# A change to a kernel

A Trainium2 kernel in raw Bass. Each change is traced through the code before it is run; then its result is given, and at the end why.

## The inputs

From the reference program:

~~~python
kernel_name = 'mk_decoder_preln_d1_seqx_r8_2ffd64'
~~~

The reference program's inputs, by name, type and shape:

~~~text
x: float32 [8, 256, 128]
ctx_1024: float32 [8, 512, 128]
L0_attn_Wq: float32 [128, 128]
L0_attn_Wk: float32 [128, 128]
L0_attn_Wv: float32 [128, 128]
L0_attn_bias_table: float32 [255, 16]
L0_attn_ln_gamma: float32 [128]
L0_attn_ln_beta: float32 [128]
L0_xattn_ln_m_g: float32 [128]
L0_xattn_ln_m_b: float32 [128]
L0_xattn_ln_l_g: float32 [128]
L0_xattn_ln_l_b: float32 [128]
L0_xattn_Wq: float32 [128, 1024]
L0_xattn_Wkv: float32 [128, 2048]
L0_xattn_Wout: float32 [1024, 128]
L0_ffn_Wg: float32 [8, 128]
L0_ffn_W1: float32 [8, 128, 512]
L0_ffn_W2: float32 [8, 256, 128]
~~~

## The kernel

This version passes the check below. Parts that the changes do not touch are left out, as marked.

~~~python
from contextlib import ExitStack
import concourse.bass as bass
import concourse.mybir as mybir
from concourse.alu_op_type import AluOpType as ALU
F32 = mybir.dt.float32
F32R = mybir.dt.float32r
U32 = mybir.dt.uint32
ACT = mybir.ActivationFunctionType
AX = mybir.AxisListType
P = 128
B, S, E = 8, 256, 128
C = 512
H = 16
D_SELF = E // H
D_CROSS = 64
EPS = 1e-5
QT = S // P
NT = B * QT
KC = C // P
L = C + S
KT = L // P
HALF = L // 2
PAIRS = H // 2
G = H // 4
N_EXP, TOP, I_FF = 8, 2, 256
N_TOK = B * S
CAP = int(N_TOK * TOP * 1.25 / N_EXP)
def wait(engine, sem, value):
# ... lines 29 to 35 stand in the diff
            return es.enter_context(nc.sbuf_tensor(name, shape, dt))
        def sem(name):
            return es.enter_context(nc.semaphore(name))
        x_all = sb("x_all", [P, NT, E])
        o_all = sb("o_all", [P, NT, E])
        xnT_all = sb("xnT_all", [P, N_TOK])
        ident = sb("ident", [P, P])
# ... lines 43 to 46 left out
        score = es.enter_context(nc.psum_tensor("score", [P, 2, 1024], F32))
        tr_a = es.enter_context(nc.psum_tensor("tr_a", [P, 512], F32))
        tr_b = es.enter_context(nc.psum_tensor("tr_b", [P, 512], F32))
        av = es.enter_context(nc.psum_tensor("av", [P, 512], F32))
        misc = es.enter_context(nc.psum_tensor("misc", [P, 512], F32))
        with ExitStack() as attentions:
# ... lines 53 to 66 stand in the diff
            rsum = at("rsum", [P, 4, 4])
            rinv = at("rinv", [P, 4, 4])
            probs = at("probs", [P, 4, 4 * S])
            probsT = at("probsT", [P, 2, 2 * KT * S])
            avT = at("avT", [P, 2, S])
            prepare(nc, es, sb, sem, locals())
            self_attention(nc, sb, sem, locals())
            latents(nc, sb, sem, locals())
# ... lines 75 to 83 stand in the diff
        ctx_sb = v["probs"][:].rearrange("p u (t e) -> p (u t) e", e=E)
        xn = v["o_all"]
        kv_full = tmp("kv_full", [P, 2, C])
# ... lines 87 to 127 stand in the diff
                pool.wait_ge(rstd_ready, 2 * k + 1)
                pool.tensor_tensor(rstd[:, 0:n, :], rstd[:, 0:n, :], half_neg[:, 0:n, :], ALU.pow).then_inc(rstd_ready, 1)
        @block.vector
        def _(dve):
            count = [0]
            def link(ins, hold):
                count[0] += 1
                ins.then_inc(vec, 1)
# ... lines 136 to 145 stand in the diff
            for t in range(NT):
                last = dve.bn_aggr(mv[:, t, :], stats[:, t, :])
                if t < NT - 1:
                    link(last, False)
            last.then_inc(var_ready, 1)
            dve.wait_ge(rstd_ready, 2)
# ... lines 152 to 157 stand in the diff
            for t in range(B * KC):
                last = dve.bn_aggr(mv[:, t, :], stats[:, t, :])
                if t < B * KC - 1:
                    link(last, False)
            last.then_inc(var_ready, 1)
            dve.wait_ge(rstd_ready, 4)
            for t in range(B * KC):
                dve.tensor_scalar(ctx_sb[:, t, :], ctx_sb[:, t, :], mv[:, t, 0:1], rstd[:, t, :],
                                  ALU.subtract, ALU.mult).then_inc(ctx_normed, 1)
# ... lines 167 to 177 stand in the diff
        @block.tensor
        def _(pe):
            pe.wait_ge(wc_loaded, 32)
            for h in range(H):
                r = slice(64 * (h % 2), 64 * (h % 2) + 64)
                at = (h % 2) * 512 + (h // 2) % 4 * P
# ... lines 184 to 186 left out
            pe.wait_ge(consts, 4)
            for k in range(NT // 4):
                if k >= 2:
                    pe.wait_ge(xt_free, k - 1)
                pe.wait_ge(x_normed, 4 * k + 4)
# ... lines 192 to 197 stand in the diff
                    pe.wait_ge(tr_free, b - 1)
                pe.wait_ge(ctx_normed, KC * (b + 1))
                for k in range(KC):
                    m = pe.transpose(bank[:, k * P:(k + 1) * P], ctx_sb[:, b * KC + k, :], ident[:])
                m.then_inc(tr_done, 1)
        @block.scalar
        def _(act):
            act.dma_start(wq_c_sb[:], v["wq_c"]).then_inc(wc_loaded, 16)
# ... lines 206 to 216 stand in the diff
                act.wait_ge(mt_done, k + 1)
                act.activation(mt_all[:, 0, 8 * k:8 * k + 8, :].rearrange("p (h o) e -> p o h e", o=2),
                               score[:, k, :].rearrange("p (o h e) -> p o h e", o=2, e=E), ACT.Copy,
                               scale=D_CROSS ** -0.5).then_inc(mt_hi, 1)
# ... lines 221 to 227 stand in the diff
                act.wait_ge(tr_done, b + 1)
                if b >= 2:
                    act.wait_ge(kv_lo, b - 1)
                act.activation(kv_full[:, b % 2, :], bank[:], ACT.Identity, scale=gb_cols[:, 0:1],
                               bias=gb_cols[:, 1:2]).then_inc(tr_free, 1)
# ... lines 233 to 285 stand in the diff
                        at = half * 512 + k * P
                        m = pe.transpose(bank[:, k * P:(k + 1) * P], probs[:, u % 4, at:at + P], ident[:])
                    m.then_inc(tr_done, 1)
            def attend(b, g):
                n = G * b + g
# ... lines 291 to 372 stand in the diff
                act.wait_ge(tr_done, 2 * n + 1)
                wait(act, av_done, G * b + g - 1)
                act.activation(probsT[:, g % 2, 0:4 * S].rearrange("p (k q) -> p k q", k=4)[:, :, qt * P:(qt + 1) * P],
# ... lines 376 to 441 stand in the diff
                dve.wait_ge(qk_done, U * b + u + 1)
                dve.tensor_reduce(nmax[:, u % 4, :], score[:, u % 2, :].rearrange("p (j k) -> p j k", j=4),
                                  axis=AX.X, op=ALU.max, negate=True).then_inc(max_done, 1)
            def evacuate_b(b, u):
                n, g, qt = U * b + u, u // QT, u % QT
                dve.wait_ge(tr_done, 2 * n + 2)
# ... lines 448 to 507 stand in the diff
    step(m)
    for t in range(n):
        m = dve.bn_aggr(mv[:, t, :], stats[:, t, :])
    m.then_inc(ready, 1)
def latents(nc, sb, sem, v):
    x_all, o_all, kvT, ident, gb_rows, gb_cols = (v[k] for k in ("x_all", "o_all", "kvT", "ident", "gb_rows", "gb_cols"))
    stats, mv, rstd, half_neg = (v[k] for k in ("stats", "mv", "rstd", "half_neg"))
    banks = (v["misc"], v["av"])
    with ExitStack() as own:
        full = own.enter_context(nc.sbuf_tensor("full", [P, NT // 4, 512], F32))
        step_done, var_ready, rstd_ready, latent_ready, tr_done, tr_free, hi_ready = (
            sem("l_" + n) for n in ("step_done", "var_ready", "rstd_ready", "latent_ready", "tr_done", "tr_free", "hi_ready"))
# ... lines 520 to 578 left out
    x_all, kvT, ident, mt_all, wv_all, wo_all = (v[k] for k in ("x_all", "kvT", "ident", "mt_all", "wv_all", "wo_all"))
    score, tr_a, tr_b, av, misc = (v[k] for k in ("score", "tr_a", "tr_b", "av", "misc"))
    nmax, rsum, rinv, probs, probsT, avT = (v[k] for k in ("nmax", "rsum", "rinv", "probs", "probsT", "avT"))
    IT = B * PAIRS // 2
    ITB = PAIRS // 2
    U = 4
    HI_LO = ((0, 0), (0, 1), (1, 0))
    with ExitStack() as own:
        def tmp(name, shape, dt=F32):
            return own.enter_context(nc.sbuf_tensor(name, shape, dt))
# ... lines 589 to 592 left out
        qk_done, max_done, exp_done, inv_done, p_ready = (sem("c_" + n) for n in ("qk_done", "max_done", "exp_done", "inv_done", "p_ready"))
        tr_done, ta_free, tb_free, av_done, avT_ready = (sem("c_" + n) for n in ("tr_done", "ta_free", "tb_free", "av_done", "avT_ready"))
        misc_full, misc_free, out_added, q_split = (sem("c_" + n) for n in ("misc_full", "misc_free", "out_added", "q_split"))
        weights_staged, tokens_staged, norm_called = (sem("c_" + n) for n in ("weights_staged", "tokens_staged", "norm_called"))
        block = own.enter_context(nc.Block())
        OUT0, Q1, V01, V23, OUT1, V45, Q2 = range(7)
        VALUES = (V01, V23, V45)
        R = 7
        def use(i, k):
            if isinstance(i, int) and i == 0:
                return 1 + (Q1, V01, V23, V45, Q2).index(k)
            return R * i + k - 1
# ... lines 605 to 625 left out
            def transposes(p, u):
                n = U * p + u
                pe.wait_ge(p_ready, n + 1)
                for half, bank, free in ((0, tr_a, ta_free), (1, tr_b, tb_free)):
                    wait(pe, free, n)
                    for k in range(KT // 2):
                        at = half * HALF + k * P
                        m = pe.transpose(bank[:, k * P:(k + 1) * P], probs[:, u % 4, at:at + P], ident[:])
                    m.then_inc(tr_done, 1)
# ... lines 635 to 720 left out
            def exponentials(p, u):
                n = U * p + u
                act.wait_ge(max_done, n + 1)
                if not isinstance(n, int) or n >= 4:
                    act.wait_ge(tr_done, 2 * n - 6)
                act.activation(probs[:, u, 0:L].rearrange("p (a k) -> p a k", a=2),
                               score[:, u % 2, :].rearrange("p (a k) -> p a k", a=2)[:, :, 0:HALF], ACT.Exp,
                               bias=nmax[:, u, 0:1], accum_out=rsum[:, u, 0:1]).then_inc(exp_done, 1)
            def evacuate_a(p, par, u):
                n, h, qt = U * p + u, u // 2, u % 2
                act.wait_ge(tr_done, 2 * n + 1)
                wait(act, av_done, p - 1)
                act.activation(probsT[:, par, KT * h * S:(KT * h + 3) * S].rearrange("p (k q) -> p k q", k=3)[:, :, qt * P:(qt + 1) * P],
                               tr_a[:, 0:HALF].rearrange("p (k q) -> p k q", k=3), ACT.Copy).then_inc(ta_free, 1)
            def evacuate_av(p, par):
                act.wait_ge(av_done, p + 1)
                wait(act, out_added, p - 1)
                act.activation(avT[:, par, :], av[:, 0:S], ACT.Copy).then_inc(avT_ready, 1)
# ... lines 739 to 794 left out
            def maxima(p, u):
                dve.wait_ge(qk_done, U * p + u + 1)
                dve.tensor_reduce(nmax[:, u, 0:1], score[:, u % 2, :].rearrange("p (a k) -> p a k", a=2)[:, :, 0:HALF],
                                  axis=AX.XY, op=ALU.max, negate=True).then_inc(max_done, 1)
            def evacuate_b(p, par, u):
                n, h, qt = U * p + u, u // 2, u % 2
                dve.wait_ge(tr_done, 2 * n + 2)
                wait(dve, av_done, p - 1)
                dve.tensor_copy(probsT[:, par, (KT * h + 3) * S:(KT * h + 6) * S].rearrange("p (k q) -> p k q", k=3)[:, :, qt * P:(qt + 1) * P],
                                tr_b[:, 0:HALF].rearrange("p (k q) -> p k q", k=3)).then_inc(tb_free, 1)
# ... lines 805 to 813 left out
            def add_output(i, n, at):
                dve.wait_ge(misc_full, at + 1)
                wait(dve, out_added, n)
                x = x_all[:, bass.ds((i // ITB) * QT, QT), :]
                dve.tensor_tensor(x, misc[:, 0:S].rearrange("p (t e) -> p t e", t=QT), x, ALU.add).then_inc(out_added, 1)
# ... lines 819 to 860 left out
            def batch(b, first=False):
                if not first:
                    pool.wait_ge(misc_full, use(ITB * b - 1, V45) + 1)
                pool.dma_start(kv[:], kvT[:, :, bass.ds(b, 1), :].rearrange("p a o l -> p a (o l)")).then_inc(tokens_staged, 16)
                for p in range(PAIRS):
                    for u in range(U):
                        divide(PAIRS * b + p, u)
# ... lines 868 to 870 left out
def experts(nc, sb, sem, v):
    x_all, o_all, xnT_all, ident = (v[k] for k in ("x_all", "o_all", "xnT_all", "ident"))
    stats, mv, rstd, half_neg = (v[k] for k in ("stats", "mv", "rstd", "half_neg"))
    misc, av, tr_a, tr_b, score = (v[k] for k in ("misc", "av", "tr_a", "tr_b", "score"))
    TT = N_TOK // 512
    with ExitStack() as own:
        def tmp(name, shape, dt=F32):
            return own.enter_context(nc.sbuf_tensor(name, shape, dt))
# ... lines 879 to 881 left out
        xnT = tmp("xnT_parts", [P, 2, N_TOK], F32R)
        w2_sb = tmp("w2_sb", [P, 2, 2, E])
        hid = tmp("hid", [P, 2, 2, 512])
        before = tmp("before", [P, P])
# ... lines 886 to 899 left out
        step_done, var_ready, rstd_ready, normed, tr_done, tr_free = (
            sem("e_" + n) for n in ("step_done", "var_ready", "rstd_ready", "normed", "tr_done", "tr_free"))
        consts, w1_hi, w1_lo, x_hi, x_lo, logits_done, chosen_ready, places_done, gap_ready, gate_exp, wg_loaded, w_loaded = (
            sem("e_" + n) for n in ("consts", "w1_hi", "w1_lo", "x_hi", "x_lo", "logits_done", "chosen_ready", "places_done", "gap_ready", "gate_exp", "wg_loaded", "w_loaded"))
# ... lines 904 to 1067 left out
        def _(act):
# ... lines 1069 to 1072 left out
            for k in range(NT // 4):
                act.wait_ge(tr_done, k + 1)
                act.activation(xnT_all[:, 512 * k:512 * k + 512], (tr_a, tr_b)[k % 2][:], ACT.Copy).then_inc(tr_free, 1)
            for k in range(NT // 4):
                act.wait_ge(tr_free, k + 1)
                act.activation(xnT[:, 0, 512 * k:512 * k + 512], xnT_all[:, 512 * k:512 * k + 512], ACT.Copy).then_inc(x_hi, 1)
# ... lines 1079 to 1081 left out
            def gelu(n, tt):
                for f in range(2):
                    act.wait_ge(up_done, 2 * n + f + 1)
                    wait(act, down_done, n - 1)
                    act.activation(hid[:, tt % 2, f, :], score[:, f, 0:512], ACT.Gelu).then_inc(gelu_done, 1)
# ... lines 1087 to 1091 left out
_INS = {
    "x_in": lambda a: a["x"].reshape(B * S, E),
    "ctx_in": lambda a: a["ctx_1024"].reshape(B * C, E),
# ... lines 1095 to 1101 stand in the diff
    "wo_c": lambda a: a["L0_xattn_Wout"].reshape(PAIRS, P, E).transpose(1, 0, 2),
    "wg": lambda a: a["L0_ffn_Wg"].T,
    "w1": lambda a: a["L0_ffn_W1"],
    "w2": lambda a: a["L0_ffn_W2"],
}
def kernel(**inputs):
    import numpy as np
    import concourse.bacc as bacc
    from concourse.bass_utils import run_bass_kernel_spmd
    a = {k: np.asarray(x) for k, x in inputs.items()}
# ... lines 1112 to 1117 stand in the diff
    build(nc, out=out, **aps)
    r = run_bass_kernel_spmd(nc, [arrays], core_ids=[0])
    return r.results[0]["out"].reshape(B, S, E)
~~~

## The check

Each version is built for the chip and then run in the instruction-level simulator with its race detector on. The run must end, and the outputs must be finite and agree with the reference within bounds. A version can fail by a data race, a semaphore race, a deadlock, NaN or inf, wrong values, a read of memory that it has not written, or a refusal by the build. The simulator fills memory that was never written with NaN and refuses most reads of bytes that still belong to an earlier tile.

## Change 1, to the kernel above

~~~diff
--- before.py
+++ after.py
@@ -29,7 +29,7 @@
     if isinstance(value, int) and value <= 0:
         return
     engine.wait_ge(sem, value)
-def build(nc, x_in, ctx_in, wq_s, wk_s, wv_s, line_in, ln_rows, ln_cols, wq_c, wk_c, wv_c, wo_c, wg, w1, w2, out):
+def build(nc, x_in, ctx_in, wq_s, wk_s, wv_s, line_in, row_masks, ln_rows, ln_cols, wq_c, wk_c, wv_c, wo_c, wg, w1, w2, out):
     es = ExitStack()
     with es:
         def sb(name, shape, dt=F32):
@@ -53,14 +53,13 @@
             def at(name, shape, dt=F32):
                 return attentions.enter_context(nc.sbuf_tensor(name, shape, dt))
             kvT = at("kvT", [P, 2, B, L], F32R)
-            bias = at("bias", [P, QT, H, S])
             mt_all = at("mt_all", [P, 2, H, E], F32R)
             wv_all = at("wv_all", [P, 2, H * D_CROSS], F32R)
             wo_all = at("wo_all", [P, PAIRS, E])
-            wq_sb = at("wq_sb", [P, E])
-            wk_sb = at("wk_sb", [P, E])
-            wv_sb = at("wv_sb", [P, 4 * P])
-            head_mask = at("head_mask", [P, H])
+            wq_stack = at("wq_stack", [P, G, P])
+            wk_stack = at("wk_stack", [P, G, P])
+            v_all = at("v_all", [P, NT, E])
+            masks = at("masks", [P, 8])
             gb_rows = at("gb_rows", [P, 2, E])
             gb_cols = at("gb_cols", [P, 4])
             nmax = at("nmax", [P, 4, 4])
@@ -75,9 +74,9 @@
             cross_attention(nc, sb, sem, locals())
         experts(nc, sb, sem, locals())
 def prepare(nc, es, sb, sem, v):
-    x_all, kvT, bias, mt_all, ident, misc, score = (v[k] for k in ("x_all", "kvT", "bias", "mt_all", "ident", "misc", "score"))
+    x_all, kvT, mt_all, ident, misc, score = (v[k] for k in ("x_all", "kvT", "mt_all", "ident", "misc", "score"))
     stats, mv, rstd, half_neg, xnT_all = (v[k] for k in ("stats", "mv", "rstd", "half_neg", "xnT_all"))
-    head_mask, gb_cols, gb_rows = v["head_mask"], v["gb_cols"], v["gb_rows"]
+    gb_cols, gb_rows = v["gb_cols"], v["gb_rows"]
     with ExitStack() as own:
         def tmp(name, shape):
             return own.enter_context(nc.sbuf_tensor(name, shape, F32))
@@ -87,41 +86,45 @@
         wv_full = tmp("wv_full", [P, H * D_CROSS])
         wq_c_sb = tmp("wq_c_sb", [P, PAIRS, E])
         wk_c_sb = tmp("wk_c_sb", [P, PAIRS, E])
+        wq_sb = tmp("wq_sb", [P, E])
+        wk_sb = tmp("wk_sb", [P, E])
+        wv_sb = tmp("wv_sb", [P, E])
+        mirror = tmp("mirror", [P, P])
+        v_rev = tmp("v_rev", [P, NT, E])
         line = tmp("line", [H, 2 * S])
-        line_dram = nc.dram_tensor("line_dram", (H, P, 2 * S), F32)
+        bias = v["probsT"][:].rearrange("p a (h k) -> p (a h) k", k=S + P)
+        line_dram = nc.dram_tensor("line_dram", (H, 2 * S), F32)
         x_loaded, ctx_loaded, wc_loaded, w_loaded = sem("x_loaded"), sem("ctx_loaded"), sem("wc_loaded"), sem("w_loaded")
         line_loaded, line_made, line_stored, bias_loaded = sem("line_loaded"), sem("line_made"), sem("line_stored"), sem("bias_loaded")
         consts, vec, var_ready, rstd_ready = sem("consts"), sem("p_vec"), sem("p_var_ready"), sem("p_rstd_ready")
-        mt_hi, wv_hi, kv_hi, kv_lo = sem("mt_hi"), sem("wv_hi"), sem("kv_hi"), sem("kv_lo")
-        x_normed, xt_done, xt_free, wv_cleared = sem("x_normed"), sem("xt_done"), sem("xt_free"), sem("wv_cleared")
+        mt_hi, mt_lo, wv_hi, kv_hi, kv_lo = sem("mt_hi"), sem("mt_lo"), sem("wv_hi"), sem("kv_hi"), sem("kv_lo")
+        x_normed, xt_done, xt_free, stacked = sem("x_normed"), sem("xt_done"), sem("xt_free"), sem("stacked")
+        v_done, v_free, rev_done, rev_free, shift_done = sem("v_done"), sem("v_free"), sem("rev_done"), sem("rev_free"), sem("shift_done")
         ctx_normed, mt_done, tr_done, tr_free = sem("ctx_normed"), sem("mt_done"), sem("p_tr_done"), sem("p_tr_free")
         block = own.enter_context(nc.Block())
         @block.sync
         def _(sp):
             sp.dma_start(x_all[:], v["x_in"].rearrange("(t p) e -> p t e", p=P)).then_inc(x_loaded, 16)
-            sp.dma_start(line[:, S:2 * S - 1], v["line_in"]).then_inc(line_loaded, 16)
+            sp.dma_start(line[:, 0:S - 1], v["line_in"]).then_inc(line_loaded, 16)
             sp.dma_start(ctx_sb[:], v["ctx_in"].rearrange("(t p) e -> p t e", p=P)).then_inc(ctx_loaded, 16)
-            sp.wait_ge(line_made, 2)
-            sp.dma_start(line_dram.ap(), line[:].rearrange("h (o k) -> h o k", o=1).to_broadcast([H, P, 2 * S])).then_inc(line_stored, 16)
+            sp.wait_ge(line_made, 1)
+            sp.dma_start(line_dram.ap(), line[:]).then_inc(line_stored, 16)
             sp.wait_ge(line_stored, 16)
-            for qt in range(QT):
-                window = bass.AP(line_dram, S - 1 - qt * P, [[2 * S - 1, P], [2 * S * P, H], [1, S]])
-                sp.dma_start(bias[:, qt], window).then_inc(bias_loaded, 16)
-            sp.wait_ge(bias_loaded, 16 * QT)
-            sp.wait_ge(w_loaded, 16 * 7)
+            for half in range(2):
+                window = bass.AP(line_dram, half * (H // 2) * 2 * S, [[1, P], [2 * S, H // 2], [1, S + P]])
+                sp.dma_start(bias[:, half * (H // 2):(half + 1) * (H // 2), :], window).then_inc(bias_loaded, 16)
+            sp.wait_ge(bias_loaded, 32)
+            sp.wait_ge(w_loaded, 16 * 8)
         @block.gpsimd
         def _(pool):
             pool.memset(ident[:], 0.0).then_inc(consts, 1)
-            pool.memset(head_mask[:], 1.0).then_inc(consts, 1)
+            pool.memset(mirror[:], 0.0).then_inc(consts, 1)
             pool.memset(half_neg[:], -0.5).then_inc(consts, 1)
             pool.wait_ge(consts, 3)
             pool.affine_select(out=ident[:], in_=ident[:], compare_op=ALU.not_equal, fill=1.0,
                                base=0, pattern=[[-1, P]], channel_multiplier=1).then_inc(consts, 1)
-            pool.affine_select(out=head_mask[:], in_=head_mask[:], compare_op=ALU.is_ge, fill=0.0,
-                               base=0, pattern=[[-D_SELF, H]], channel_multiplier=1).then_inc(consts, 1)
-            pool.wait_ge(consts, 5)
-            pool.affine_select(out=head_mask[:], in_=head_mask[:], compare_op=ALU.is_ge, fill=0.0,
-                               base=D_SELF - 1, pattern=[[D_SELF, H]], channel_multiplier=-1).then_inc(consts, 1)
+            pool.affine_select(out=mirror[:], in_=mirror[:], compare_op=ALU.not_equal, fill=1.0,
+                               base=1 - P, pattern=[[1, P]], channel_multiplier=1).then_inc(consts, 1)
             for k, n in enumerate((NT, B * KC)):
                 pool.wait_ge(var_ready, k + 1)
                 pool.tensor_scalar(rstd[:, 0:n, :], mv[:, 0:n, 1:2], EPS, 1.0, ALU.add, ALU.mult).then_inc(rstd_ready, 1)
@@ -136,10 +139,8 @@
                 if hold:
                     dve.wait_ge(vec, count[0])
                 return ins
-            dve.memset(v["wv_sb"][:], 0.0).then_inc(wv_cleared, 1)
             dve.wait_ge(line_loaded, 16)
-            dve.tensor_copy(line[:, 0:S], line[:, S:S + 1].to_broadcast([H, S])).then_inc(line_made, 1)
-            dve.memset(line[:, 2 * S - 1:2 * S], 0.0).then_inc(line_made, 1)
+            dve.tensor_copy(line[:, S - 1:2 * S], line[:, S - 2:S - 1].to_broadcast([H, S + 1])).then_inc(line_made, 1)
             dve.wait_ge(x_loaded, 16)
             for t in range(NT):
                 link(dve.bn_stats(stats[:, t, :], x_all[:, t, :]), t == NT - 1)
@@ -152,6 +153,14 @@
             for t in range(NT):
                 dve.tensor_scalar(xn[:, t, :], x_all[:, t, :], mv[:, t, 0:1], rstd[:, t, :],
                                   ALU.subtract, ALU.mult).then_inc(x_normed, 1)
+            dve.wait_ge(w_loaded, 16 * 8)
+            for dst, src, by in ((v["wq_stack"], wq_sb, E ** -0.5), (v["wk_stack"], wk_sb, 1.0)):
+                dve.tensor_scalar(dst[:].rearrange("p g (j c d) -> p (g j) c d", j=4, c=4),
+                                  src[:].rearrange("p (h o d) -> p h o d", o=1, d=D_SELF).to_broadcast([P, H, 4, D_SELF]),
+                                  by, None, ALU.mult).then_inc(stacked, 1)
+            for k in range(NT // 4):
+                dve.wait_ge(rev_done, k + 1)
+                dve.tensor_copy(v_rev[:, 4 * k:4 * k + 4, :], (v["tr_a"], v["tr_b"])[k % 2][:].rearrange("p (t e) -> p t e", t=4)).then_inc(rev_free, 1)
             dve.wait_ge(ctx_loaded, 16)
             for t in range(B * KC):
                 link(dve.bn_stats(stats[:, t, :], ctx_sb[:, t, :]), t == B * KC - 1)
@@ -167,11 +176,16 @@
             for k in range(2):
                 dve.wait_ge(mt_hi, k + 1)
                 for o in range(2):
-                    dve.scalar_tensor_tensor(out=mt_all[:, 1, 8 * k + o:8 * k + 8:2, :],
+                    m = dve.scalar_tensor_tensor(out=mt_all[:, 1, 8 * k + o:8 * k + 8:2, :],
                                              in0=score[:, k, 512 * o:512 * o + 512].rearrange("p (h e) -> p h e", e=E), scalar=D_CROSS ** -0.5,
                                              in1=mt_all[:, 0, 8 * k + o:8 * k + 8:2, :].bitcast(F32), op0=ALU.mult, op1=ALU.subtract)
+                m.then_inc(mt_lo, 1)
             dve.wait_ge(wv_hi, 1)
             dve.tensor_tensor(v["wv_all"][:, 1, :], wv_full[:], v["wv_all"][:, 0, :].bitcast(F32), ALU.subtract)
+            for k in range(2 * QT):
+                dve.wait_ge(shift_done, k + 1)
+                dve.tensor_copy(v["o_all"][:].rearrange("p (b t) (h d) -> p t h b d", t=QT, d=D_SELF)[:, k % 2, (k // 2) * 8:(k // 2) * 8 + 8],
+                                score[:, k // 2, (k % 2) * 512:(k % 2) * 512 + 512].rearrange("p (h b d) -> p h b d", h=8, b=B))
             for b in range(B):
                 dve.wait_ge(kv_hi, b + 1)
                 dve.tensor_tensor(kvT[:, 1, b, 0:C], kv_full[:, b % 2, :], kvT[:, 0, b, 0:C].bitcast(F32), ALU.subtract).then_inc(kv_lo, 1)
@@ -192,6 +206,34 @@
                 for j in range(4):
                     m = pe.transpose((v["tr_a"], v["tr_b"])[k % 2][:, j * P:(j + 1) * P], xn[:, 4 * k + j, :], ident[:])
                 m.then_inc(xt_done, 1)
+            pe.wait_ge(w_loaded, 16 * 8)
+            for k in range(NT // 4):
+                pe.wait_ge(xt_free, NT // 4)
+                if k >= 2:
+                    pe.wait_ge(v_free, k - 1)
+                for j in range(4):
+                    t = 4 * k + j
+                    m = pe.matmul((v["tr_a"], v["tr_b"])[k % 2][:, j * P:(j + 1) * P], xnT_all[:, t * P:(t + 1) * P], wv_sb[:], start=True, stop=True)
+                m.then_inc(v_done, 1)
+            pe.wait_ge(consts, 5)
+            for k in range(NT // 4):
+                pe.wait_ge(v_free, NT // 4)
+                if k >= 2:
+                    pe.wait_ge(rev_free, k - 1)
+                pe.matmul((v["tr_a"], v["tr_b"])[k % 2][:], mirror[:], v["v_all"][:, 4 * k:4 * k + 4, :].rearrange("p t e -> p (t e)"),
+                          start=True, stop=True).then_inc(rev_done, 1)
+            pe.wait_ge(rev_free, NT // 4)
+            pe.wait_ge(mt_lo, 2)
+            for half in range(2):
+                pe.wait_ge(bias_loaded, 16 * half + 16)
+                for qt in range(QT):
+                    for h in range(8 * half, 8 * half + 8):
+                        for kt in range(QT):
+                            at = P * (1 - kt) + P * qt
+                            m = pe.matmul(score[:, half, qt * 512 + (h % 8) * 64:qt * 512 + (h % 8) * 64 + 64], bias[:, h, at:at + P],
+                                          v_rev[:].rearrange("p (b t) e -> p t b e", t=QT)[:, kt, :, h * D_SELF:(h + 1) * D_SELF],
+                                          start=kt == 0, stop=kt == 1)
+                    m.then_inc(shift_done, 1)
             for b in range(B):
                 bank = (misc, v["av"])[b % 2]
                 if b >= 2:
@@ -206,11 +248,10 @@
             act.dma_start(wk_c_sb[:], v["wk_c"]).then_inc(wc_loaded, 16)
             act.dma_start(gb_cols[:], v["ln_cols"]).then_inc(w_loaded, 16)
             act.dma_start(gb_rows[:], v["ln_rows"].rearrange("(o k) e -> o k e", o=1).to_broadcast([P, 2, E])).then_inc(w_loaded, 16)
-            act.dma_start(v["wq_sb"][:], v["wq_s"]).then_inc(w_loaded, 16)
-            act.dma_start(v["wk_sb"][:], v["wk_s"]).then_inc(w_loaded, 16)
-            act.wait_ge(wv_cleared, 1)
-            act.dma_start(v["wv_sb"].rearrange("p (h c) -> p h c", c=32)[:, :, 0:D_SELF],
-                          v["wv_s"].rearrange("p (h c) -> p h c", c=D_SELF)).then_inc(w_loaded, 16)
+            act.dma_start(wq_sb[:], v["wq_s"]).then_inc(w_loaded, 16)
+            act.dma_start(wk_sb[:], v["wk_s"]).then_inc(w_loaded, 16)
+            act.dma_start(wv_sb[:], v["wv_s"]).then_inc(w_loaded, 16)
+            act.dma_start(v["masks"][:], v["row_masks"]).then_inc(w_loaded, 16)
             act.dma_start(wv_full[:], v["wv_c"]).then_inc(w_loaded, 16)
             act.dma_start(v["wo_all"][:], v["wo_c"]).then_inc(w_loaded, 16)
             for k in range(2):
@@ -221,7 +262,11 @@
             for k in range(NT // 4):
                 act.wait_ge(xt_done, k + 1)
                 act.activation(xnT_all[:, 512 * k:512 * k + 512], (v["tr_a"], v["tr_b"])[k % 2][:], ACT.Copy).then_inc(xt_free, 1)
-            act.wait_ge(w_loaded, 16 * 7)
+            for k in range(NT // 4):
+                act.wait_ge(v_done, k + 1)
+                act.activation(v["v_all"][:, 4 * k:4 * k + 4, :], (v["tr_a"], v["tr_b"])[k % 2][:].rearrange("p (t e) -> p t e", t=4),
+                               ACT.Copy).then_inc(v_free, 1)
+            act.wait_ge(w_loaded, 16 * 8)
             act.activation(v["wv_all"][:, 0, :], wv_full[:], ACT.Copy).then_inc(wv_hi, 1)
             for b in range(B):
                 bank = (misc, v["av"])[b % 2]
@@ -233,53 +278,41 @@
                 act.wait_ge(tr_free, b + 1)
                 act.activation(kvT[:, 0, b, 0:C], kv_full[:, b % 2, :], ACT.Copy).then_inc(kv_hi, 1)
 def self_attention(nc, sb, sem, v):
-    xnT_all, o_all, bias, ident, head_mask = (v[k] for k in ("xnT_all", "o_all", "bias", "ident", "head_mask"))
-    wq_sb, wk_sb, wv_sb = v["wq_sb"], v["wk_sb"], v["wv_sb"]
+    xnT_all, o_all, v_all, ident, masks = (v[k] for k in ("xnT_all", "o_all", "v_all", "ident", "masks"))
+    wq_stack, wk_stack = v["wq_stack"], v["wk_stack"]
     score, tr_a, tr_b, av, misc = (v[k] for k in ("score", "tr_a", "tr_b", "av", "misc"))
-    nmax, rsum, rinv, probs, probsT, avT = (v[k] for k in ("nmax", "rsum", "rinv", "probs", "probsT", "avT"))
+    nmax, probs, probsT, avT = (v[k] for k in ("nmax", "probs", "probsT", "avT"))
     U = G * QT
     with ExitStack() as own:
-        def tmp(name, shape):
-            return own.enter_context(nc.sbuf_tensor(name, shape, F32))
-        xnT = tmp("xnT", [P, S])
-        q_next = tmp("q_next", [P, S])
-        qT = tmp("qT", [P, S])
-        kT = tmp("kT", [P, S])
-        q_scale = tmp("q_scale", [P, 1])
-        k_diag = tmp("k_diag", [P, H, S])
-        v_pad = tmp("v_pad", [P, QT, 4 * P])
-        qk_done, max_done, exp_done, inv_done, p_ready = (sem("s_" + n) for n in ("qk_done", "max_done", "exp_done", "inv_done", "p_ready"))
-        tr_done, ta_free, tb_free, av_done, avT_ready = (sem("s_" + n) for n in ("tr_done", "ta_free", "tb_free", "av_done", "avT_ready"))
-        scale_ready, misc_full, misc_free, q_ready, kd_ready, x_staged = (sem("s_" + n) for n in ("scale_ready", "misc_full", "misc_free", "q_ready", "kd_ready", "x_staged"))
+        def tmp(name, shape, dt=F32):
+            return own.enter_context(nc.sbuf_tensor(name, shape, dt))
+        high = tmp("high", [P, 2, S], F32R)
+        q_parts = tmp("q_parts", [P, G, S], F32R)
+        k_parts = tmp("k_parts", [P, 2, S])
+        k_diag = tmp("k_diag", [P, G, 4, S], F32R)
+        v_pad = tmp("v_pad", [P, QT, G, 4, 32])
+        sum_inv = tmp("sum_inv", [P, QT, 4, 1])
+        share = tmp("share", [P, QT, 4, D_SELF])
+        qk_done, max_done, exp_done, high_ready, k_ready, kd_ready = (sem("s_" + n) for n in ("qk_done", "max_done", "exp_done", "high_ready", "k_ready", "kd_ready"))
+        tr_done, ta_free, tb_free, av_done, avT_ready, v_ready = (sem("s_" + n) for n in ("tr_done", "ta_free", "tb_free", "av_done", "avT_ready", "v_ready"))
+        proj_done, out_full, out_free, divided, cleared = (sem("s_" + n) for n in ("proj_done", "out_full", "out_free", "divided", "cleared"))
         block = own.enter_context(nc.Block())
-        OUT2, V0, OUT3, V1, OUT0, PROJECT, OUT1 = range(7)
-        R = 7
-        def use(b, k):
-            if isinstance(b, int) and b == -1:
-                return 0
-            if isinstance(b, int) and b == 0 and k == V0:
-                return 1
-            if isinstance(b, int) and b == B - 1 and k == OUT1:
-                return R * b + k - 2
-            if isinstance(b, int) and b == B:
-                return R * (B - 1) + (5 if k == OUT2 else 6)
-            return R * b + k - 1
+        def known(x):
+            return isinstance(x, int)
         @block.tensor
         def _(pe):
             def scores(b, u):
                 g, qt, n = u // QT, u % QT, U * b + u
-                if u == 0:
-                    pe.wait_ge(q_ready, b + 1)
                 if qt == 0:
                     pe.wait_ge(kd_ready, G * b + g + 1)
                 wait(pe, exp_done, n - 1)
                 for j in range(2):
-                    m = pe.matmul(score[:, u % 2, j * 512:(j + 1) * 512], qT[:, qt * P:(qt + 1) * P],
-                                  k_diag[:, 4 * g + 2 * j:4 * g + 2 * j + 2, :], start=True, stop=True)
+                    m = pe.matmul(score[:, u % 2, j * 512:(j + 1) * 512], q_parts[:, g, qt * P:(qt + 1) * P],
+                                  k_diag[:, g, 2 * j:2 * j + 2, :], start=True, stop=True)
                 m.then_inc(qk_done, 1)
             def transposes(b, u):
                 n = U * b + u
-                pe.wait_ge(p_ready, n + 1)
+                pe.wait_ge(exp_done, n + 1)
                 for half, bank, free in ((0, tr_a, ta_free), (1, tr_b, tb_free)):
                     wait(pe, free, n)
                     for k in range(4):
@@ -291,82 +324,67 @@
                 pe.wait_ge(ta_free, QT * n + QT)
                 pe.wait_ge(tb_free, QT * n + QT)
                 wait(pe, avT_ready, n)
-                if g == 0:
-                    pe.wait_ge(misc_free, use(b, V1) + 1)
+                pe.wait_ge(v_ready, n + 1)
                 for kt in range(QT):
                     for j in range(4):
-                        m = pe.matmul(av[32 * j:32 * j + 32, 0:S], v_pad[:, kt, (4 * g + j) * 32:(4 * g + j + 1) * 32],
+                        m = pe.matmul(av[32 * j:32 * j + 32, 0:S], v_pad[:, kt, g, j, :],
                                       probsT[:, g % 2, (2 * j + kt) * S:(2 * j + kt + 1) * S],
                                       start=kt == 0, stop=kt == QT - 1, tile_position=(0, 32 * j))
                 m.then_inc(av_done, 1)
-            def natural(b, g, at):
-                wait(pe, misc_free, at)
+            def natural(b, g):
+                splits = G * b + G + 3 + g
+                wait(pe, k_ready, min(splits, G * B) if known(splits) else splits)
+                wait(pe, out_free, G * b + g)
                 pe.wait_ge(avT_ready, G * b + g + 1)
                 for qt in range(QT):
                     m = pe.transpose(misc[:, qt * P:(qt + 1) * P], avT[:, g % 2, qt * P:(qt + 1) * P], ident[:])
-                m.then_inc(misc_full, 1)
-            def project_qk(b):
-                wait(pe, misc_free, use(b, PROJECT))
-                pe.wait_ge(x_staged, b + 2)
-                pe.matmul(misc[:, 0:S], wq_sb[:], xnT[:], start=True, stop=True)
-                pe.matmul(misc[:, S:2 * S], wk_sb[:], xnT[:], start=True, stop=True).then_inc(misc_full, 1)
-            def project_v(b, kt):
-                wait(pe, misc_free, use(b, (V0, V1)[kt]))
-                pe.matmul(misc[:], xnT[:, kt * P:(kt + 1) * P], wv_sb[:], start=True, stop=True).then_inc(misc_full, 1)
-            def batch(b, first=False, last=False):
-                scores(b, 0)
-                if not first:
-                    attend(b - 1, 2)
-                    transposes(b - 1, 6)
-                scores(b, 1)
-                if not first:
-                    transposes(b - 1, 7)
-                    natural(b - 1, 2, use(b, OUT2))
-                scores(b, 2)
-                if not first:
-                    attend(b - 1, 3)
-                transposes(b, 0)
-                project_v(b, 0)
-                scores(b, 3)
-                transposes(b, 1)
-                if not first:
-                    natural(b - 1, 3, use(b, OUT3))
-                project_v(b, 1)
-                scores(b, 4)
-                attend(b, 0)
-                transposes(b, 2)
-                scores(b, 5)
-                transposes(b, 3)
-                natural(b, 0, use(b, OUT0))
-                scores(b, 6)
-                attend(b, 1)
-                transposes(b, 4)
-                if not last:
-                    project_qk(b)
-                scores(b, 7)
-                transposes(b, 5)
-                natural(b, 1, use(b, OUT1))
-            project_qk(-1)
-            batch(0, first=True)
+                m.then_inc(out_full, 1)
+            def project(b, g):
+                wait(pe, k_ready, G * b + g)
+                wait(pe, out_free, G * (b - 1) - 2 + g)
+                for k, w in enumerate((wq_stack, wk_stack)):
+                    m = pe.matmul(misc[:, k * S:(k + 1) * S], w[:, g, :], xnT_all[:, bass.ds(b * S, S)], start=True, stop=True)
+                m.then_inc(proj_done, 1)
+            def slot(b, u, first=False, last=False):
+                if u < U:
+                    scores(b, u)
+                if u % 2:
+                    if not last and u < U:
+                        project(b + 1, u // 2)
+                else:
+                    if u >= 6:
+                        natural(b, (u - 6) // 2)
+                    elif not first:
+                        natural(b - 1, (u + 2) // 2)
+                    if u >= 4:
+                        if (u - 4) // 2 < G:
+                            attend(b, (u - 4) // 2)
+                    elif not first:
+                        attend(b - 1, (u + 4) // 2)
+                if u >= 2:
+                    if u - 2 < U:
+                        transposes(b, u - 2)
+                elif not first:
+                    transposes(b - 1, U + u - 2)
+            for g in range(G):
+                project(0, g)
+            for u in range(U):
+                slot(0, u, first=True)
             with pe.Fori(1, B - 1) as b:
-                batch(b)
-            batch(B - 1, last=True)
-            attend(B - 1, 2)
-            transposes(B - 1, 6)
-            transposes(B - 1, 7)
-            natural(B - 1, 2, use(B, OUT2))
-            attend(B - 1, 3)
-            natural(B - 1, 3, use(B, OUT3))
+                for u in range(U):
+                    slot(b, u)
+            for u in range(U + 5):
+                slot(B - 1, u, last=True)
         @block.scalar
         def _(act):
             def exponentials(b, u):
                 n = U * b + u
                 act.wait_ge(max_done, n + 1)
-                if not isinstance(n, int) or n >= 4:
+                if not known(n) or n >= 4:
                     act.wait_ge(tr_done, 2 * n - 6)
                 for j in range(4):
                     m = act.activation(probs[:, u % 4, j * S:(j + 1) * S], score[:, u % 2, j * S:(j + 1) * S], ACT.Exp,
-                                       bias=nmax[:, u % 4, j:j + 1], accum_out=rsum[:, u % 4, j:j + 1])
+                                       bias=nmax[:, u % 4, j:j + 1])
                 m.then_inc(exp_done, 1)
             def evacuate_a(b, u):
                 n, g, qt = U * b + u, u // QT, u % QT
@@ -376,66 +394,38 @@
                                tr_a[:].rearrange("p (k q) -> p k q", k=4), ACT.Copy).then_inc(ta_free, 1)
             def evacuate_av(b, g):
                 act.wait_ge(av_done, G * b + g + 1)
+                wait(act, out_full, G * b + g - 1)
                 act.activation(avT[:, g % 2, :], av[:, 0:S], ACT.Copy).then_inc(avT_ready, 1)
-            def evacuate_qk(b):
-                act.wait_ge(misc_full, use(b, PROJECT) + 1)
-                wait(act, q_ready, b + 1)
-                wait(act, kd_ready, G * b + G)
-                act.activation(q_next[:], misc[:, 0:S], ACT.Copy)
-                act.activation(kT[:], misc[:, S:2 * S], ACT.Copy).then_inc(misc_free, 1)
-            def evacuate_v(b, kt):
-                act.wait_ge(misc_full, use(b, (V0, V1)[kt]) + 1)
-                wait(act, av_done, G * b)
-                act.activation(v_pad[:, kt, :], misc[:], ACT.Copy).then_inc(misc_free, 1)
-            def evacuate_natural(b, g, at):
-                act.wait_ge(misc_full, at + 1)
-                act.activation(o_all[:, bass.ds(QT * b, QT), g * 32:(g + 1) * 32].rearrange("p t (j c) -> p t j c", c=D_SELF),
-                               misc[:, 0:S].rearrange("p (t j c) -> p t j c", t=QT, j=4)[:, :, :, 0:D_SELF],
-                               ACT.Copy).then_inc(misc_free, 1)
-            def batch(b, first=False, last=False):
-                if not first:
-                    evacuate_av(b - 1, 2)
-                    evacuate_a(b - 1, 6)
-                exponentials(b, 0)
-                if not first:
-                    evacuate_a(b - 1, 7)
-                    evacuate_natural(b - 1, 2, use(b, OUT2))
-                exponentials(b, 1)
-                if not first:
-                    evacuate_av(b - 1, 3)
-                evacuate_a(b, 0)
-                evacuate_v(b, 0)
-                exponentials(b, 2)
-                evacuate_a(b, 1)
-                if not first:
-                    evacuate_natural(b - 1, 3, use(b, OUT3))
-                evacuate_v(b, 1)
-                exponentials(b, 3)
-                evacuate_av(b, 0)
-                evacuate_a(b, 2)
-                exponentials(b, 4)
-                evacuate_a(b, 3)
-                evacuate_natural(b, 0, use(b, OUT0))
-                exponentials(b, 5)
-                evacuate_av(b, 1)
-                evacuate_a(b, 4)
-                if not last:
-                    evacuate_qk(b)
-                exponentials(b, 6)
-                evacuate_a(b, 5)
-                evacuate_natural(b, 1, use(b, OUT1))
-                exponentials(b, 7)
-            evacuate_qk(-1)
-            batch(0, first=True)
+            def high_parts(b, g):
+                act.wait_ge(proj_done, G * b + g + 1)
+                for k in range(2):
+                    m = act.activation(high[:, k, :], misc[:, k * S:(k + 1) * S], ACT.Copy, scale=masks[:, 5 + 2 * k:6 + 2 * k])
+                m.then_inc(high_ready, 1)
+            def slot(b, u, first=False, last=False):
+                if u % 2 and u < U and not last:
+                    high_parts(b + 1, u // 2)
+                if u >= 2:
+                    if u - 2 < U:
+                        evacuate_a(b, u - 2)
+                elif not first:
+                    evacuate_a(b - 1, U + u - 2)
+                if u % 2 == 0:
+                    if u >= 4:
+                        if (u - 4) // 2 < G:
+                            evacuate_av(b, (u - 4) // 2)
+                    elif not first:
+                        evacuate_av(b - 1, (u + 4) // 2)
+                if u < U:
+                    exponentials(b, u)
+            for g in range(G):
+                high_parts(0, g)
+            for u in range(U):
+                slot(0, u, first=True)
             with act.Fori(1, B - 1) as b:
-                batch(b)
-            batch(B - 1, last=True)
-            evacuate_av(B - 1, 2)
-            evacuate_a(B - 1, 6)
-            evacuate_a(B - 1, 7)
-            evacuate_natural(B - 1, 2, use(B, OUT2))
-            evacuate_av(B - 1, 3)
-            evacuate_natural(B - 1, 3, use(B, OUT3))
+                for u in range(U):
+                    slot(b, u)
+            for u in range(U + 5):
+                slot(B - 1, u, last=True)
         @block.vector
         def _(dve):
             def maxima(b, u):
@@ -448,60 +438,82 @@
                 wait(dve, av_done, G * b + g - 1)
                 dve.tensor_copy(probsT[:, g % 2, 4 * S:8 * S].rearrange("p (k q) -> p k q", k=4)[:, :, qt * P:(qt + 1) * P],
                                 tr_b[:].rearrange("p (k q) -> p k q", k=4)).then_inc(tb_free, 1)
-            def normalize(b, u):
-                n, g, qt = U * b + u, u // QT, u % QT
-                dve.wait_ge(exp_done, n + 1)
-                dve.reciprocal(rinv[:, u % 4, :], rsum[:, u % 4, :]).then_inc(inv_done, 1)
-                dve.wait_ge(inv_done, n + 1)
-                for j in range(4):
-                    m = dve.scalar_tensor_tensor(out=probs[:, u % 4, j * S:(j + 1) * S], in0=probs[:, u % 4, j * S:(j + 1) * S],
-                                                 scalar=rinv[:, u % 4, j:j + 1], in1=bias[:, qt, 4 * g + j, :],
-                                                 op0=ALU.mult, op1=ALU.add)
-                m.then_inc(p_ready, 1)
-            def batch(b, first=False):
+            def split(b, g):
+                n = G * b + g
+                dve.wait_ge(high_ready, n + 1)
+                wait(dve, qk_done, U * (b - 1) + QT * (g + 1))
+                dve.scalar_tensor_tensor(out=q_parts[:, g, :], in0=misc[:, 0:S], scalar=masks[:, 4:5], in1=high[:, 0, :].bitcast(F32),
+                                         op0=ALU.mult, op1=ALU.add)
+                wait(dve, kd_ready, n - 1)
+                dve.scalar_tensor_tensor(out=k_parts[:, g % 2, :], in0=misc[:, S:2 * S], scalar=masks[:, 6:7], in1=high[:, 1, :].bitcast(F32),
+                                         op0=ALU.mult, op1=ALU.add).then_inc(k_ready, 1)
+            def add_output(b, g):
+                n = G * b + g
+                dve.wait_ge(out_full, n + 1)
+                out = misc[:, 0:S].rearrange("p (t j c) -> p t j c", t=QT, j=4)
+                dve.reciprocal(sum_inv[:], out[:, :, :, D_SELF:D_SELF + 1]).then_inc(divided, 1)
+                dve.wait_ge(divided, 2 * n + 1)
+                dve.tensor_tensor(share[:], out[:, :, :, 0:D_SELF], sum_inv[:].to_broadcast([P, QT, 4, D_SELF]), ALU.mult).then_inc(divided, 1)
+                dve.wait_ge(divided, 2 * n + 2)
+                o = o_all[:, bass.ds(QT * b, QT), g * 32:(g + 1) * 32].rearrange("p t (j c) -> p t j c", c=D_SELF)
+                dve.tensor_tensor(o, share[:], o, ALU.add).then_inc(out_free, 1)
+            def slot(b, u, first=False, last=False):
+                if u < U:
+                    maxima(b, u)
+                if u % 2:
+                    if not last and u < U:
+                        split(b + 1, u // 2)
+                elif u >= 6:
+                    add_output(b, (u - 6) // 2)
+                elif not first:
+                    add_output(b - 1, (u + 2) // 2)
+                if u >= 2:
+                    if u - 2 < U:
+                        evacuate_b(b, u - 2)
+                elif not first:
+                    evacuate_b(b - 1, U + u - 2)
+            for g in range(G):
+                split(0, g)
+            for u in range(U):
+                slot(0, u, first=True)
+            with dve.Fori(1, B - 1) as b:
                 for u in range(U):
-                    maxima(b, u)
-                    if u >= 2:
-                        evacuate_b(b, u - 2)
-                    elif not first:
-                        evacuate_b(b - 1, U + u - 2)
-                    if u >= 1:
-                        normalize(b, u - 1)
-                    elif not first:
-                        normalize(b - 1, U - 1)
-            batch(0, first=True)
-            with dve.Fori(1, B) as b:
-                batch(b)
-            evacuate_b(B - 1, U - 2)
-            normalize(B - 1, U - 1)
-            evacuate_b(B - 1, U - 1)
+                    slot(b, u)
+            for u in range(U + 5):
+                slot(B - 1, u, last=True)
         @block.gpsimd
         def _(pool):
-            def stage_x(b):
-                if not (isinstance(b, int) and b == -1):
-                    pool.wait_ge(misc_full, use(b, V1) + 1)
-                pool.tensor_copy(xnT[:], xnT_all[:, bass.ds(S * (b + 1), S)]).then_inc(x_staged, 1)
+            def stage_values(b, g):
+                wait(pool, av_done, G * (b - 1) + g + 1)
+                pool.tensor_copy(v_pad[:, :, g, :, 0:D_SELF],
+                                 v_all[:, bass.ds(QT * b, QT), g * 32:(g + 1) * 32].rearrange("p t (j c) -> p t j c", c=D_SELF)).then_inc(v_ready, 1)
             def spread_keys(b, g):
-                if not (isinstance(b, int) and b == -1):
-                    pool.wait_ge(qk_done, U * b + QT * (g + 1))
-                pool.tensor_tensor(k_diag[:, 4 * g:4 * g + 4, :],
-                                   kT[:].rearrange("p (o k) -> p o k", o=1).to_broadcast([P, 4, S]),
-                                   head_mask[:, 4 * g:4 * g + 4].rearrange("p (h o) -> p h o", o=1).to_broadcast([P, 4, S]),
+                pool.wait_ge(k_ready, G * b + g + 1)
+                pool.tensor_tensor(k_diag[:, g, :, :],
+                                   k_parts[:, g % 2:g % 2 + 1, :].to_broadcast([P, 4, S]),
+                                   masks[:, 0:4].rearrange("p (h o) -> p h o", o=1).to_broadcast([P, 4, S]),
                                    ALU.mult).then_inc(kd_ready, 1)
-            def next_batch(b):
-                stage_x(b)
-                pool.wait_ge(misc_free, use(b, PROJECT) + 1)
-                for g in range(G - 1):
-                    spread_keys(b, g)
-                if not (isinstance(b, int) and b == -1):
-                    pool.wait_ge(qk_done, U * b + U)
-                pool.tensor_tensor(qT[:], q_next[:], q_scale[:].to_broadcast([P, S]), ALU.mult).then_inc(q_ready, 1)
-                spread_keys(b, G - 1)
-            pool.memset(q_scale[:], E ** -0.5).then_inc(scale_ready, 1)
-            pool.wait_ge(scale_ready, 1)
-            next_batch(-1)
-            with pool.Fori(0, B - 1) as b:
-                next_batch(b)
+            def batch(b):
+                stage_values(b, 2)
+                spread_keys(b + 1, 0)
+                stage_values(b, 3)
+                spread_keys(b + 1, 1)
+                stage_values(b + 1, 0)
+                spread_keys(b + 1, 2)
+                stage_values(b + 1, 1)
+                spread_keys(b + 1, 3)
+            pool.memset(v_pad[:], 0.0).then_inc(cleared, 1)
+            pool.wait_ge(cleared, 1)
+            pool.memset(v_pad[:, :, :, :, D_SELF:D_SELF + 1], 1.0).then_inc(cleared, 1)
+            for g in range(G):
+                spread_keys(0, g)
+            stage_values(0, 0)
+            stage_values(0, 1)
+            batch(0)
+            with pool.Fori(1, B - 1) as b:
+                batch(b)
+            stage_values(B - 1, 2)
+            stage_values(B - 1, 3)
 def norm_stats(dve, step, x, n, stats, mv, ready):
     for t in range(n):
         m = dve.bn_stats(stats[:, t, :], x[:, t, :])
@@ -1095,7 +1107,7 @@
     "wq_s": lambda a: a["L0_attn_Wq"].T,
     "wk_s": lambda a: a["L0_attn_Wk"].T,
     "wv_s": lambda a: a["L0_attn_Wv"].T,
-    "line_in": lambda a: a["L0_attn_bias_table"][::-1].T,
+    "line_in": lambda a: a["L0_attn_bias_table"].T,
     "wq_c": lambda a: a["L0_xattn_Wq"].T.reshape(PAIRS, P, E).transpose(1, 0, 2),
     "wk_c": lambda a: a["L0_xattn_Wkv"][:, :H * D_CROSS].T.reshape(PAIRS, P, E).transpose(1, 0, 2),
     "wv_c": lambda a: a["L0_xattn_Wkv"][:, H * D_CROSS:],
@@ -1112,6 +1124,10 @@
     arrays = {k: np.ascontiguousarray(lay(a)) for k, lay in _INS.items()}
     arrays["ln_rows"] = np.stack([a["L0_attn_ln_gamma"], a["L0_attn_ln_beta"]])
     arrays["ln_cols"] = np.stack([a["L0_xattn_ln_m_g"], a["L0_xattn_ln_m_b"], a["L0_xattn_ln_l_g"], a["L0_xattn_ln_l_b"]], axis=1)
+    row = np.arange(P)
+    low_q, low_k = row % 32 // 16, row % 16 // 8
+    arrays["row_masks"] = np.stack([*(row // 32 == j for j in range(4)), low_q, 1 - 2 * low_q, low_k, 1 - 2 * low_k],
+                                   axis=1).astype(np.float32)
     nc = bacc.Bacc("TRN2", target_bir_lowering=False, num_devices=1)
     aps = {k: nc.dram_tensor(k, x.shape, mybir.dt.from_np(x.dtype), kind="ExternalInput").ap() for k, x in arrays.items()}
     out = nc.dram_tensor("out", (B * S, E), F32, kind="ExternalOutput").ap()
~~~

### Trace

1. The hunks, in order.
 - `build`: new argument `row_masks`.
 - Allocations: `bias`, `wq_sb`, `wk_sb`, `wv_sb`, `head_mask` leave; `wq_stack`, `wk_stack`, `v_all`, `masks` enter.
 - `prepare` set-up: temporaries `mirror`, `v_rev`; `bias` becomes a view of `probsT`; `line_dram` is (H, 512); new semaphores.
 - sync: two window DMAs on `bias_loaded`. gpsimd: `mirror`.
 - vector: line fill, stacked weights, `v_rev`, `mt_lo`, shift copies to `o_all`.
 - tensor: value projection, row reversal, shift matmuls into `score`.
 - scalar: `masks` load, eighth `w_loaded`, `v_all` evacuation.
 - `self_attention`: all five queues rewritten around `slot`; `misc` shared by `project` and `natural`.
 - Host: `line_in` unreversed, `row_masks` built.

2. Does the new line hold the old bias? Old index was 255+k-q into a line whose upper part is the reversed table. For j=k-q≥1 it gave table[255-j], and for j≤0 table[254]. New: `bias[p,h,c]` is line[p+c]. `mirror` is one where p+k=127, so `v_rev` partition p holds value row 127-p. With `at = P * (1 - kt) + P * qt` the index is 255+q-k: table[255-j] for j≥1, else the fill copied from column 254. They agree. The largest read in a row is 127+383=510 of 512, and `at+P` is at most 384.

3. Is the alias sound? `probsT` has 2*3072 floats; 3072=8*384, so `(a h)` gives 16 heads of 384. `ctx_sb` is in `probs`, a different tensor. The first later write of `probsT` shown is in the next Block. Closed. Removing the 32 KiB `bias` outweighs the new temporaries, so no space sum is needed.

4. Who orders the bias bytes before the shift matmuls? The writer is:
`for half in range(2):` ... `sp.dma_start(bias[:, half * (H // 2):(half + 1) * (H // 2), :], window).then_inc(bias_loaded, 16)`.
No wait stands between the two starts, so both DMAs are in flight, both adding to `bias_loaded`. The reader is `pe.wait_ge(bias_loaded, 16 * half + 16)`: 16 for half 0, 32 for half 1.
 Can 16 be reached without the first DMA having landed? The Trainium skill (DMA: Bandwidth & Descriptors) says that a DMA's 16 is made of +1 from engines that finish independently, and that two DMAs in flight on one semaphore can fill the first one's count with the second one's early completions. The same page says completion is not FIFO per issuing engine, so the shared SP queue does not help. For example, 15 increments of half 0 and one of half 1 give 16 with part of heads 0..7 still stale.

5. Does another wait cover it? Before that wait PE passes `rev_free` 4 and `mt_lo` 2. Those come from the x, ctx and weight chains; none passes through SP's `sp.wait_ge(bias_loaded, 32)`, which binds SP alone. The half-0 wait is therefore the only guard on the first eight heads. The replaced code waited only for the total, `16 * QT`. This is followed as a fault: different increments can meet the wait.

6. Other DMA waits: `w_loaded` has gb_cols, gb_rows, wq, wk, wv, masks, wv_full, wo = 8 loads, and all its printed waits ask 16*8. `line_stored` has one DMA. `line_made` is now one increment and the wait asks 1. Closed.

7. Banks in `prepare`. Value matmuls on `tr_a`/`tr_b` wait `xt_free` 4, then `v_free` k-1; reversal waits `v_free` 4 and `rev_free` k-1. Shift matmuls overwrite `score` after `mt_lo` 2, which follows both DVE reads of each half; DVE waits `mt_hi` first, covering the ACT read. Each pair `start=kt == 0, stop=kt == 1` is adjacent, so a later clear of bits cannot hurt a finished group. `shift_done` counts (half, qt) as 1..4 and DVE uses `k // 2`, `k % 2`: matching. `o_all` is also `xn`, whose transposes precede on the in-order PE.

8. Deadlock in `prepare`? DVE reaches `mt_lo` after the context normalisation, which needs pool's second rstd only. PE waits there before context transposes; DVE waits `shift_done` before `kv_lo`. ACT gives `v_free` before `wv_hi`. No cycle.

9. `consts`: three memsets plus two selects make 5; `ident` is the fourth, on one queue. `consts` 5 guards `mirror`.

10. `misc` in self-attention, middle batch b. Order is natural(b-1,1), project(b+1,0), natural(b-1,2), project(b+1,1), natural(b-1,3), project(b+1,2), natural(b,0), project(b+1,3). natural(b-1,1) asks `k_ready` 4(b-1)+8=4b+4, the count after split(b,3). natural(b,0) asks 4b+7, after split(b+1,2). project(b+1,0) asks `out_free` 4b-2, after add_output(b-1,1). For the last batch `min(splits, 32)` caps. All match.

11. Slots of buffers. `k_parts` waits `kd_ready` n-1, so spread n-2 is done. `q_parts` waits `qk_done` through group g's scores of the former batch, and `k_diag` inherits that through `k_ready`. `high` is rewritten after `proj_done`, which followed the earlier split. `avT` waits `out_full` n-1. `probs` waits `tr_done` 2n-6. `v_pad` waits the former attend, with its zeros and ones written earlier on Pool. Closed.

12. Progress: split(b+1,1) at DVE slot 3 needs ACT's high_parts first in slot 3, needing PE project after scores(b,3), which needs exponentials only through slot 1. Pool order 2,3,0,1 of staging gives `v_ready` in n order; stage(b+1,1) waits attend(b,1), whose values were staged a batch earlier. The tail `range(U + 5)` reaches natural(7,3) at slot 12. No cycle.

13. Values: masks give hi/lo products over four 8-row strips per head; column 8 of `v_pad` is one, so `out[:, :, :, D_SELF]` is the row sum. The division reads one PSUM operand per instruction, with `divided` waits at 2n+1 and 2n+2. Legal and consistent. Per-partition `scale=masks[...]` on ACTIVATE is an operand form the Trainium skill describes.

14. Weighing: the only fault found is the wait for 16 on a semaphore shared by two in-flight DMAs. It exists whatever the timing, although stale data would need an unlucky one. A semaphore check would meet it at the first shift matmul, before any value could be judged. The forecast is a semaphore race; the remaining doubt is whether the detector orders the two DMAs by their common queue.

Verdict before the run: it fails with a semaphore race (chance of passing: 24 in 100).

### Result

The version failed with a semaphore race.

~~~text
SemaphoreRace: PE (I-358) waits for semaphore $107 bias_loaded >= 16, which can be met by SP (I-58) (incremented it to 16) and also by SP (I-59) (incremented it to 32): on hardware the wait may pass after either.
~~~

## Trying a fix

Steps 4 and 5 found this fault. I-58 and I-59 are the two window DMAs on SP, both adding 16 to `bias_loaded`; I-358 is PE's half-0 wait for 16. A semaphore for each half keeps both DMAs in flight and the half-by-half start.

~~~diff
--- before.py
+++ after.py
@@ -96,5 +96,6 @@
         line_dram = nc.dram_tensor("line_dram", (H, 2 * S), F32)
         x_loaded, ctx_loaded, wc_loaded, w_loaded = sem("x_loaded"), sem("ctx_loaded"), sem("wc_loaded"), sem("w_loaded")
-        line_loaded, line_made, line_stored, bias_loaded = sem("line_loaded"), sem("line_made"), sem("line_stored"), sem("bias_loaded")
+        line_loaded, line_made, line_stored = sem("line_loaded"), sem("line_made"), sem("line_stored")
+        bias_loaded = (sem("bias_loaded_0"), sem("bias_loaded_1"))
         consts, vec, var_ready, rstd_ready = sem("consts"), sem("p_vec"), sem("p_var_ready"), sem("p_rstd_ready")
         mt_hi, mt_lo, wv_hi, kv_hi, kv_lo = sem("mt_hi"), sem("mt_lo"), sem("wv_hi"), sem("kv_hi"), sem("kv_lo")
@@ -113,6 +114,7 @@
             for half in range(2):
                 window = bass.AP(line_dram, half * (H // 2) * 2 * S, [[1, P], [2 * S, H // 2], [1, S + P]])
-                sp.dma_start(bias[:, half * (H // 2):(half + 1) * (H // 2), :], window).then_inc(bias_loaded, 16)
-            sp.wait_ge(bias_loaded, 32)
+                sp.dma_start(bias[:, half * (H // 2):(half + 1) * (H // 2), :], window).then_inc(bias_loaded[half], 16)
+            for half in range(2):
+                sp.wait_ge(bias_loaded[half], 16)
             sp.wait_ge(w_loaded, 16 * 8)
         @block.gpsimd
@@ -226,5 +228,5 @@
             pe.wait_ge(mt_lo, 2)
             for half in range(2):
-                pe.wait_ge(bias_loaded, 16 * half + 16)
+                pe.wait_ge(bias_loaded[half], 16)
                 for qt in range(QT):
                     for h in range(8 * half, 8 * half + 8):
~~~

Each bias semaphore now has one DMA and reaches 16 only through it, so neither PE wait can be met by the other half. SP still waits for both. One more semaphore is taken; the message's number 107 leaves room below 256. The remaining doubt is a fault in the rewritten self-attention that the early stop hid, but its `misc`, `k_ready` and `out_free` counts agree on recount, so a pass is likely. Chance of passing: 88 in 100.

The patched version passed the check.

With one semaphore per half the check finds no race; the patched version was not run on a chip. The patch cures the fault: each 16 now has a single source, half 0 can still start before half 1 lands, and nothing of the change is given up. One figure in the forecast shows less than claimed: "number 107" is the number of `bias_loaded` itself, not a count of semaphores in use.

## Why change 1 failed

The deciding rule stands in the Trainium skill's DMA page: with two DMAs in flight on one semaphore, only the full total tells what has landed, because the later one's early engine completions can fill the earlier one's count.

The fault could reach the results on a chip: the first shift matmuls could read stale `bias` bytes. That page reports such stale reads on trn2 in one test program; this kernel was not run on a chip. Before the change the printed wait was SP's, for the total `16 * QT`.

The trace in hindsight. Steps 4 and 5 decided it: the 15 + 1 arithmetic and the absence of any other guard on the first half. The result settles the doubt in step 14: SP's queue does not make the checker order the two DMAs. The pass of the patched version agrees with step 14 that this was the only fault.

Step 1 is false where it says that in `self_attention` "all five queues" were "rewritten around `slot`": the function has four queues, tensor, scalar, vector and gpsimd, and the gpsimd queue is built on `batch`. Step 8 is false where it says that the context normalisation needs "pool's second rstd only": `dve.wait_ge(ctx_loaded, 16)` stands before its statistics too. Neither touches the verdict.

To carry over. When a change adds a wait for part of a DMA semaphore's total, check the increments that the wait does not count. Each must be ordered after the wait, or after the increments that the wait counts. If one is ordered after neither, the partial count does not identify which transfer landed, even on one issuing queue.
